# A change to a kernel

A Trainium2 kernel in raw Bass. Each change is traced through the code before it is run; then its result is given, and at the end why.

## The inputs

From the reference program:

~~~python
kernel_name = 'mk_recurrent_d2_jaxref_r8_273d60'
~~~

The reference program's inputs, by name, type and shape:

~~~text
L0_attn_x: float32 [2, 1024, 128]
L0_attn_w_qkv: float32 [128, 3072]
L0_attn_b_qkv: float32 [3072]
L0_attn_w_out: float32 [1024, 128]
L0_attn_b_out: float32 [128]
L0_ffn_router_w: float32 [128, 16]
L0_ffn_router_bias: float32 [16]
L0_ffn_expert_gate_w: float32 [15, 128, 64]
L0_ffn_expert_up_w: float32 [15, 128, 64]
L0_ffn_expert_down_w: float32 [15, 64, 128]
L0_ffn_conv_w: float32 [64, 128, 3]
L0_ffn_shared_up_w: float32 [128, 64]
L0_ffn_shared_down_w: float32 [64, 128]
L1_attn_gamma: float32 [128]
L1_attn_w_qkv: float32 [128, 3072]
L1_attn_w_out: float32 [1024, 128]
L1_ffn_w1_w: float32 [512, 128]
L1_ffn_w1_s: float32 [512]
L1_ffn_w2_w: float32 [512, 128]
L1_ffn_w2_s: float32 [512]
L1_ffn_h1_w: float32 [512, 512]
L1_ffn_h1_s: float32 [512]
L1_ffn_h2_w: float32 [512, 512]
L1_ffn_h2_s: float32 [512]
L1_ffn_w3_w: float32 [128, 512]
L1_ffn_w3_s: float32 [128]
~~~

## The kernel

This version passes the check below. Parts that the changes do not touch are left out, as marked.

~~~python
import math
from contextlib import ExitStack
import concourse.bass as bass
from concourse import mybir
F32 = mybir.dt.float32
F32R = mybir.dt.float32r
ACT = mybir.ActivationFunctionType
ALU = mybir.AluOpType
AX_X = mybir.AxisListType.X
P = 128
SEQS, LEN = 2, 1024
TOKENS = SEQS * LEN
CH = 512
CHUNKS = TOKENS // CH
HALVES = LEN // CH
HEADS, HD = 16, 64
PAIRS = HEADS // 2
STEPS = SEQS * PAIRS
KT = LEN // P
TT = CH // P
EXPERTS = 16
# ... lines 22 to 33 left out
LO = 32
KB = 1024
W_QK = 2 * P
W_V = W_QK + P
class Place:
    def __init__(self, nc, ctx, tag=""):
        self.nc, self.ctx, self.tag = nc, ctx, tag
    def sb(self, name, shape, dt=F32):
        return self.ctx.enter_context(self.nc.sbuf_tensor(self.tag + name, shape, dt))
    def ps(self, name, shape):
        return self.ctx.enter_context(self.nc.psum_tensor(self.tag + name, shape, F32))
    def sem(self, name):
        return self.ctx.enter_context(self.nc.semaphore(self.tag + name))
# ... lines 47 to 51 left out
        self.nc, self.at, self.tag = nc, -(-start // 32) * 32, tag
    def sb(self, name, shape, dt=F32):
        t = self.nc.alloc_sbuf_tensor_at(self.tag + name, shape, dt, offset=self.at)
        self.at += -(-4 * math.prod(shape[1:]) // 32) * 32
        return t
class Const:
    pass
def tile(t):
    return slice(t * P, t * P + P)
def load_queries(act, a, w, s_bq):
    for s in range(SEQS):
        rows = slice(HD * s, HD * s + HD)
# ... lines 64 to 66 left out
def load_keys(sp, a, w, s_bk):
    for s in range(SEQS):
        rows = slice(HD * s, HD * s + HD)
# ... lines 70 to 74 left out
def first_norm(nc, c, a, x, xn, eps, weights_t, moe_raw, moe_w, sel_raw, sel, w, room, at, banks,
# ... lines 76 to 96 left out
    norm, inverse = (room.sb(n, [P, 2, TT]) for n in ("norm", "inv"))
# ... lines 98 to 100 left out
        at.sem(n) for n in ("s_ident", "s_cols", "s_wq", "s_wo0", "s_mask0", "s_bq", "s_bk", "s_bv", "s_pos", "s_l", "s_raw"))
# ... lines 102 to 105 left out
        at.sem(n) for n in ("s_logits", "s_lg", "s_whi0", "s_parts", "s_route", "s_rex", "s_turn", "s_wt", "s_pad"))
# ... lines 107 to 109 left out
    PARTS = len(SPLIT)
# ... lines 111 to 114 left out
    def part(t, i):
        size = t.shape[1] // PARTS
# ... lines 117 to 209 left out
    def tensor(pe, i):
        if i not in MEAN and i != VAR and i not in SPREAD and i != LOGITS and i not in TURNED:
            return
        if i == 0:
            pe.wait_ge(s_cur, 1)
        elif i == 1:
            bank_free(pe, 0)
        else:
            pe.wait_ge(s_oc, 2 * (i - 2) + 1)
        if i in MEAN:
            for p in MEAN[i]:
                tensor_mean(pe, p, bank[p % 2])
        elif i == VAR:
            for p in (2, 3):
                tensor_var(pe, p, bank[0][:, p % 2 * TT:p % 2 * TT + TT])
        elif i in SPREAD:
            pe.wait_ge(s_rs, 3)
            tensor_spread(pe, SPREAD[i], bank[0])
        elif i == LOGITS:
            pe.wait_ge(s_l, 32)
            pe.wait_ge(s_cur, CHUNKS)
            tensor_logits(pe, range(ALL // 2))
        else:
            pe.wait_ge(s_route, ROUTE["lo"])
            k = TURNED[i]
            for t in range(TT):
                mm = pe.transpose(bank[0][:, tile(t)], cm[:, k * TT + t, :], c.ident[:, :])
            mm.then_inc(s_turn, 1)
# ... lines 238 to 249 left out
    def scalar_square(act, p):
# ... lines 251 to 253 left out
        act.activation(centred[:, p % 2, :], bank[p % 2], ACT.Copy).then_inc(s_cen, 1)
# ... lines 255 to 268 left out
    def scalar(act, i):
        if i in MEAN:
            for p in MEAN[i]:
                scalar_square(act, p)
        elif i == VAR:
            act.wait_ge(s_var, CHUNKS)
            act.activation(norm[:, :, :].rearrange("r p t -> r (p t)"), bank[0][:, 0:2 * TT], ACT.Sqrt, bias=eps[:, :])\
               .then_inc(s_sd, 1)
        elif i == LOGITS + 1:
            act.wait_ge(s_route, ROUTE["sh"])
            act.activation(ex[:, :, :], ex[:, :, :], ACT.Exp).then_inc(s_rex, 1)
        elif i in TURNED:
            k = TURNED[i]
            act.wait_ge(s_turn, k + 1)
            act.activation(weights_t[:, k, :], bank[0], ACT.Copy).then_inc(s_wt, 1)
# ... lines 284 to 294 left out
    def vector_inverse(dve, p):
        dve.wait_ge(s_sd, p + 1)
        dve.reciprocal(inverse[:, :, TILES[p]], norm[:, :, TILES[p]]).then_inc(s_rs, 1)
# ... lines 298 to 301 left out
    def vector_end(dve, i):
        if i == VAR:
            dve.wait_ge(s_sd, 3)
            dve.reciprocal(inverse[:, :, :], norm[:, :, :]).then_inc(s_rs, 1)
# ... lines 306 to 316 left out
    def vector(dve, i):
        if i == LOGITS + 1:
            dve.wait_ge(s_lg, 1)
            dve.reduce_max(top[:, :], lg[:, :, :], AX_X).then_inc(s_route, 1)
            dve.wait_ge(s_route, ROUTE["sh0"])
            dve.tensor_tensor(ex[:, :, :], lg[:, :, :], wide(top), ALU.subtract).then_inc(s_route, 1)
        elif i == LOGITS + 2:
            dve.wait_ge(s_rex, 1)
            dve.reduce_sum(sm[:, :], ex[:, :, :], AX_X).then_inc(s_route, 1)
            dve.wait_ge(s_route, ROUTE["sm"])
            dve.reciprocal(rsm[:, :], sm[:, :]).then_inc(s_route, 1)
# ... lines 328 to 333 left out
        elif i == LOGITS + 5:
            dve.reduce_sum(two[:, :], m8[:, :, 0:2], AX_X).then_inc(s_route, 1)
            dve.wait_ge(s_route, ROUTE["two"])
            dve.tensor_scalar(two_eps[:, :], two[:, :], 1e-6, None, ALU.add).then_inc(s_route, 1)
        elif i == LOGITS + 6:
            dve.wait_ge(s_route, ROUTE["two_eps"])
            dve.reciprocal(rtwo[:, :], two_eps[:, :]).then_inc(s_route, 1)
# ... lines 341 to 367 left out
    def gpsimd_begin(pool):
# ... lines 369 to 379 left out
        pool.tensor_tensor(less[:, :], c.ident[:, :], c.mean[:, :], ALU.subtract).then_inc(s_less, 1)
# ... lines 381 to 409 left out
def head_attention(nc, c, xn, w, f, room, at, banks, s_oc):
# ... lines 411 to 417 left out
    UNIT = 4
# ... lines 419 to 435 left out
    s_bvh = at.sem("s_bvh")
    o = room.sb("o", [P, G, SEQS, PAIRS, GROUPS])
    pj_ps = [banks[:, n, :].rearrange("r (h t) -> r h t", h=UNIT) for n in range(2)]
# ... lines 439 to 442 left out
    s_same = at.sem("s_same")
    s_pj, s_q, s_k, s_vo, s_kb = (at.sem(n) for n in ("s_pj", "s_q", "s_k", "s_vo", "s_kb"))
    s_wvhi, s_wvlo, s_xvhi, s_xvlo, s_vst = (at.sem(n) for n in ("s_wvhi", "s_wvlo", "s_xvhi", "s_xvlo", "s_vst"))
    s_vt = [at.sem(f"s_vt{i}") for i in range(2)]
    s_score, s_mul, s_red, s_wide, s_o = (at.sem(n) for n in ("s_score", "s_mul", "s_red", "s_wide", "s_o"))
    s_top, s_sub, s_ex, s_sum, s_rec, s_prob, s_pt, s_ptc, s_y, s_yc = (
        at.sem(n) for n in ("s_top", "s_sub", "s_ex", "s_sum", "s_rec", "s_prob", "s_pt", "s_ptc", "s_y", "s_yc"))
    def rows(seq):
        return slice(HD * seq, HD * seq + HD)
# ... lines 452 to 464 left out
    def wait_heads(engine):
        for sem in f.s_wkv:
            engine.wait_ge(sem, 16)
# ... lines 468 to 475 left out
    def tensor_project(pe, b, u):
# ... lines 477 to 491 left out
        if u >= 2 * QU:
# ... lines 493 to 501 left out
            pe.matmul(to, lo, w.wv_hi[:, heads, :], start=False, stop=True).then_inc(s_pj, 1)
# ... lines 503 to 512 left out
        mm.then_inc(s_pj, 1)
# ... lines 514 to 578 left out
    def tensor(pe, i):
        ahead = 1 if i == 0 else 0
        for b, u in units(i, range(ahead)):
            tensor_project(pe, b, u)
        tensor_scores(pe, i, 0)
        tensor_scores(pe, i, 1)
        for b, u in units(i, range(ahead, 2)):
            tensor_project(pe, b, u)
        for quarter in range(4):
            if i >= 2:
                tensor_out(pe, i - 2, quarter // 2, quarter % 2)
            for b, u in units(i, (2 + quarter,) if i % 2 else ((), (2, 3), (), (4, 5))[quarter]):
                tensor_project(pe, b, u)
        if i >= 1:
            tensor_turn(pe, i - 1)
        f.tensor(pe, i)
        if i >= 2:
            tensor_y(pe, i - 2)
        f.tensor_end(pe, i)
# ... lines 598 to 600 left out
    def vector_project(dve, b, u):
# ... lines 602 to 604 left out
        if u < 2 * QU:
# ... lines 606 to 609 left out
            dve.wait_ge(s_pj, n + 1)
            dve.tensor_tensor(k[b % 2][:, heads, :], pj_ps[n % 2][:, :, :], kb[:, heads, :], ALU.add).then_inc(s_k, 1)
# ... lines 612 to 617 left out
        dve.wait_ge(s_pj, n + 1)
# ... lines 619 to 626 left out
    def vector_reduce(dve, i, half):
# ... lines 628 to 631 left out
        dve.reduce_sum(by_group(sc[i % 2])[:, :, of, :],
                       sm[half][:, :, :, :].rearrange("r s g (h t) -> r s g h t", t=FEW), AX_X).then_inc(s_red, 1)
# ... lines 634 to 650 left out
    def vector(dve, i):
        n = i - 1
        ahead = 1 if i == 0 else 0
# ... lines 654 to 659 left out
        if 0 <= n:
            dve.wait_ge(s_ex, n + 1)
            dve.reduce_sum(total[n % 2][:, :, :], by_group(ex[n % 2]), AX_X).then_inc(s_sum, 1)
            dve.wait_ge(s_sum, n + 1)
            dve.reciprocal(rtotal[n % 2][:, :, :], total[n % 2][:, :, :]).then_inc(s_rec, 1)
# ... lines 665 to 673 left out
        dve.reduce_max(top[i % 2][:, :, :], by_group(sc[i % 2]), AX_X).then_inc(s_top, 1)
        f.vector(dve, i)
        f.vector_end(dve, i)
    def vector_last(dve):
# ... lines 678 to 682 left out
        dve.reduce_sum(total[n % 2][:, :, :], by_group(ex[n % 2]), AX_X).then_inc(s_sum, 1)
        dve.wait_ge(s_sum, n + 1)
        dve.reciprocal(rtotal[n % 2][:, :, :], total[n % 2][:, :, :]).then_inc(s_rec, 1)
# ... lines 686 to 689 left out
    def scalar_project(act, b, u):
# ... lines 691 to 697 left out
        act.wait_ge(s_pj, n + 1)
# ... lines 699 to 704 left out
    def scalar_tokens(act, b):
        wait_tokens(act, b)
        if b >= 2:
            act.wait_ge(s_pj, (b - 1) * UNITS)
# ... lines 709 to 711 left out
    def scalar_begin(act):
# ... lines 713 to 720 left out
        act.activation(w.wv_hi[:, :, :], w.wkv[:, :, HD:P], ACT.Copy).then_inc(s_wvhi, 1)
        act.wait_ge(f.s_bv, 16)
        act.activation(w.bv[:, :, :], w.bv_raw[:, :].rearrange("r (n h) -> r h n", h=HEADS), ACT.Copy).then_inc(s_bvh, 1)
        f.scalar_table(act)
    def scalar_out(act, n, r):
# ... lines 726 to 728 left out
        act.activation(o[:, r * G // 2:r * G // 2 + G // 2, :, :, :].rearrange("r t s p g -> r (t s p g)"),
                       o_ps[r][:, :, :, :].rearrange("r t s n -> r (t s n)"), ACT.Copy).then_inc(s_oc, 1)
# ... lines 731 to 733 left out
    def scalar_turned(act, n):
# ... lines 735 to 737 left out
        act.activation(pt[:, :, :, :, :].rearrange("r s l h t -> r (s l h t)"), p_ps, ACT.Copy).then_inc(s_ptc, 1)
    def scalar_y(act, n):
        act.wait_ge(s_y, n + 1)
        tokens = c.y[:, :].rearrange("r (s b o g t) -> r s b o g t", s=SEQS, t=G, g=GROUPS, o=BLK // TURN)
        act.activation(tokens[:, :, n // 2, n % 2, :, :].rearrange("r s g t -> r t s g"),
                       y_ps.rearrange("r s n -> r (s n)").rearrange("r (t s g) -> r t s g", s=SEQS, t=G),
                       ACT.Copy).then_inc(s_yc, 1)
    def scalar(act, i):
        if i >= 1:
            scalar_exp(act, i - 1)
        for b, u in units(i, (0, 1) if i % 2 else ()):
            scalar_project(act, b, u)
        if i % 2 and i // 2 + 1 < BLOCKS:
            scalar_tokens(act, i // 2 + 1)
        if i >= 2:
            scalar_out(act, i - 2, 0)
            scalar_out(act, i - 2, 1)
        for b, u in units(i, () if i % 2 else (4,)):
            scalar_project(act, b, u)
        if i >= 1:
            scalar_turned(act, i - 1)
        for b, u in units(i, () if i % 2 else (5,)):
            scalar_project(act, b, u)
        if i >= 2:
            scalar_y(act, i - 2)
        f.scalar(act, i)
    def gpsimd_keys(pool, b, j):
# ... lines 765 to 769 left out
        pool.tensor_tensor(kb[:, heads, :], w.pos[:, b * BLK:b * BLK + BLK].unsqueeze(1).to_broadcast([P, UNIT, BLK]),
                           w.bk[:, heads].unsqueeze(2).to_broadcast([P, UNIT, BLK]), ALU.add).then_inc(s_kb, 1)
# ... lines 772 to 781 left out
    def gpsimd_tokens(pool, b):
        pool.wait_ge(s_xvhi, b + 1)
        if b >= 2:
            pool.wait_ge(s_pj, (b - 1) * UNITS)
# ... lines 786 to 841 left out
def experts(nc, c, f, head, x, xn, xr, xr_hi, xr_lo, eps, weights_t, moe_w, sel, at, only, keep):
# ... lines 843 to 854 left out
    norm, inverse, rnorm, rclip, rinverse = (keep.sb(n, [P, TT]) for n in ("n1norm", "n1inv", "r1norm", "r1clip", "r1inv"))
    s_g, s_u, s_w, s_sg, s_su, s_h, s_hhi, s_hlo, s_y = (
        at.sem(n) for n in ("s_g", "s_u", "s_w", "s_sg", "s_su", "s_h", "s_hhi", "s_hlo", "s_y"))
    s_xhi, s_xlo, s_w8, s_own, s_sum, s_gate, s_gated, s_new = (
        at.sem(n) for n in ("s_xhi", "s_xlo", "s_w8", "s_own", "s_sum", "s_gate", "s_gated", "s_new"))
    s_mean, s_cen, s_sq, s_var, s_sd, s_rs, s_spread, s_xn = (
        at.sem(n) for n in ("s_mean", "s_cen", "s_sq", "s_var", "s_sd", "s_rs", "s_spread", "s_xn"))
    s_rsq, s_rvar, s_rsd, s_rclip, s_rrs, s_rspread, s_xr, s_xrhi, s_xrlo = (
        at.sem(n) for n in ("s_rsq", "s_rvar", "s_rsd", "s_rclip", "s_rrs", "s_rspread", "s_xr", "s_xrhi", "s_xrlo"))
    s_gcol = at.sem("s_gcol")
# ... lines 865 to 912 left out
    def scalar_norm(act, kn, name):
# ... lines 914 to 935 left out
        elif name == "xr_hi":
            act.wait_ge(s_xr, kn + 1)
            act.activation(xr_hi[:, kn, :], xr[:, kn, :], ACT.Copy).then_inc(s_xrhi, 1)
    def vector_norm(dve, kn, name):
# ... lines 940 to 953 left out
        elif name == "rs":
            dve.wait_ge(s_sd, kn + 1)
            dve.reciprocal(inverse[:, :], norm[:, :]).then_inc(s_rs, 1)
# ... lines 957 to 962 left out
        elif name == "rrs":
            dve.wait_ge(s_rclip, kn + 1)
            dve.reciprocal(rinverse[:, :], rclip[:, :]).then_inc(s_rrs, 1)
# ... lines 966 to 989 left out
        mm = product(g_ps[n % 2], "wg", e, k, now, True, e < EPAIRS - 1)
# ... lines 991 to 1006 left out
    def tensor(pe, n):
        k, e = n // EPAIRS, n % EPAIRS
        after_y = e == 0 and k
        if n < ALL:
            tensor_gates(pe, n)
            if not after_y:
                tensor_weights(pe, n)
        tensor_down(pe, n)
        if n < ALL and after_y:
            tensor_weights(pe, n)
        kn, names = norms(n)
        for name in names:
            tensor_norm(pe, kn, name)
        if n < ALL and e == EPAIRS - 1:
            pe.wait_ge(s_h, n)
            pe.matmul(w_ps[0], sel[:, EPAIRS * P:], weights_t[:, k, :], start=True, stop=True).then_inc(s_w8, 1)
# ... lines 1023 to 1039 left out
    def scalar_x(act):
        act.activation(x_hi[0][:, :], xn[:, 0, :], ACT.Copy).then_inc(s_xhi, 1)
    def scalar(act, n):
        k, e = n // EPAIRS, n % EPAIRS
        if n < ALL:
            if n >= 2:
                act.wait_ge(s_su, n - 1)
            act.wait_ge(s_g, n + 1)
            act.activation(sg[n % 2][:, :], g_ps[n % 2], ACT.Silu).then_inc(s_sg, 1)
        kn, names = norms(n)
        for name in names:
            if name in FIRST:
                scalar_norm(act, kn, name)
        t = n - 1
        if 0 <= t < ALL:
            r = t % RING
            if t >= RING:
                act.wait_ge(s_y, t - RING + 1)
            act.wait_ge(s_h, t + 1)
            act.activation(h_hi[r][:, :], h[r][:, :], ACT.Copy).then_inc(s_hhi, 1)
        if e == 3 and k + 1 < CHUNKS:
            if k >= 1:
                act.wait_ge(s_u, k * EPAIRS)
            act.activation(x_hi[(k + 1) % 2][:, :], xn[:, k + 1, :], ACT.Copy).then_inc(s_xhi, 1)
        if parts(n) is not None:
            scalar_norm(act, parts(n), "xr_hi")
        for name in names:
            if name in ROOTS:
                scalar_root_table(act)
            if name not in FIRST:
                scalar_norm(act, kn, name)
# ... lines 1071 to 1123 left out
def second_attention(nc, c, head, e, a, xr, xr_hi, xr_lo, early, pairs, late, at):
    s = Const()
    w_raw = early.sb("w_raw", [P, PAIRS, W_V])
    wo = early.sb("wo", [P, PAIRS, P])
    diag = early.sb("diag_all", [P, LEN])
    q_max = early.sb("q_max", [P, LEN], F32R)
# ... lines 1130 to 1135 stand in the diff
    q_hi, q_lo, k_hi, d_hi = ([place.sb(n, [P, size], F32R) for place in (pairs, late)]
                              for n, size in (("q_hi", LEN), ("q_lo", LEN), ("k_hi", LEN), ("d_hi", LEN - TWO)))
    d_all, d_lo = [], []
    for place in (pairs, late):
        d_all.append(Region(nc, place.at).sb("d_all", [P, LEN]))
        d_lo.append(place.sb("d_lo", [P, LEN], F32R))
    k_all = early.sb("k_all", [P, LEN - TWO])
# ... lines 1143 to 1145 left out
    acc = late.sb("acc", [P, HALVES, 2, CH])
    o_sum, rden, o_n = (late.sb(n, [P, HALVES, CH]) for n in ("o_sum", "rden", "o_n"))
    st_ps, mx_ps, o_ps, pj_ps = at.banks(("st_ps", [P, 2, 2, CH]), ("mx_ps", [P, 2, CH]), ("o_ps", [P, CH]),
                                         ("pj_ps", [P, CH]))
    s_fill, s_rowfill, s_w, s_wo, s_whi, s_wlo = (
        at.sem(n) for n in ("s_fill", "s_rowfill", "s_w1", "s_wo", "s_whi1", "s_wlo"))
# ... lines 1152 to 1171 stand in the diff
    LAST = CHUNKS - 1
    NORMS_AT = {(0, 0): ("mean",), (0, 1): ("cen", "sq"), (0, 2): ("var", "sd"), (0, 3): ("rs", "spread"),
                (0, 4): ("xn", "rsq", "rvar", "rsd"), (0, 6): ("rclip", "rrs"), (0, 7): ("rspread",),
# ... lines 1175 to 1180 left out
    def after(m, b):
        if b not in AFTER:
            return None
        q = m + AHEAD[AFTER[b]]
        return (q, AFTER[b]) if 0 <= q < STEPS else None
# ... lines 1186 to 1224 left out
    count_of = {turn: n + 1 for n, turn in enumerate([t for t in turns if t[1][0] != "norm"])}
    def half_of(half):
        return slice(half * CH, half * CH + CH)
    def rows(h):
        return slice(HD * h, HD * h + HD)
    def chunk(q, half):
        return q // PAIRS * HALVES + half
    def sync(sp):
        sp.wait_ge(head.s_yc, head.TURNS)
        for p in range(PAIRS):
            sp.dma_start(w_raw[:, p, :], a["w1"][p, :, :]).then_inc(s_w, 16)
# ... lines 1236 to 1245 left out
    def unit_out(pe, q, u):
# ... lines 1247 to 1256 left out
        elif u[0] == "v":
            pe.wait_ge(s_v, 2 * q + u[1] + 1)
        elif u[0] == "den":
            pe.wait_ge(s_den, 2 * q + u[1] + 1)
        elif u[0] == "out":
            pe.wait_ge(s_out, 2 * q + u[1] + 1)
# ... lines 1263 to 1270 left out
    def tensor_unit(pe, q, u):
        p = q % PAIRS
# ... lines 1273 to 1283 left out
        if u[0] == "qk":
            _, t, half = u
            if u == QK[0] and q < PAIRS:
                pe.wait_ge(s_wlo, q + 1)
            if u == QK[0] and q % PAIRS == 0:
# ... lines 1289 to 1293 left out
        elif u[0] == "v":
            for i in range(TT):
                for h in range(2):
                    mm = pe.matmul(to[rows(h), tile(i)], xr[:, chunk(q, u[1]), i * P + h * HD:i * P + h * HD + HD],
                                   w_raw[:, p, W_QK:W_V], start=True, stop=True, skip_group_check=True)
        elif u[0] == "tr":
            pe.wait_ge(s_row, 2 * q + u[1] + 1)
            for h in range(2):
# ... lines 1302 to 1311 stand in the diff
            if q == 0 and half == 0:
                pe.wait_ge(s_wo, 16 * (2 + PAIRS))
            pe.wait_ge(s_on, 2 * q + half + 1)
            for h in range(2):
                mm = pe.matmul(pj_ps[rows(h), :], wo[:, p, rows(h)], o_n[:, half, :], start=True, stop=True,
                               skip_group_check=True)
        mm.then_inc(s_first if q == 0 and u in QK[:2] else s_pj, 1)
    def maxima_banks(q, n):
        if q == 0 and early_bank(n) is not None:
            return [st_ps[:, early_bank(n), h, :] for h in range(2)]
        if second_there(q, n):
            return [mx_ps[:, 0, :], pj_ps[:, :]]
# ... lines 1324 to 1326 left out
    def tensor_maxima(pe, q, n):
# ... lines 1328 to 1344 left out
        else:
            pe.wait_ge(s_mxr, all_out[q, n] - (2 if apart(q, n) else 1))
            m, b = batch_of(q, n)
            was = divmod(BATCHES * m + b - 1, BATCHES)
            if n % 2 and three(*was) and before(*was):
                unit_out(pe, *before(*was))
        to = maxima_banks(q, n)
        for h in range(2):
            mm = pe.matmul(to[h], q_hi[q % 2][rows(h), tile(i)], k_hi[q % 2][rows(h), half_of(keys)],
# ... lines 1354 to 1356 left out
        half, j = slot // KT, slot % KT
# ... lines 1358 to 1383 left out
    def tensor_outputs(pe, m, slot):
        half, j = slot // KT, slot % KT
        if slot == 0:
            pe.wait_ge(s_v, 2 * m + 2)
        if j == 0:
            if m or half:
                pe.wait_ge(s_osum, 2 * m + half)
# ... lines 1391 to 1423 left out
    def tensor(pe, m, b):
        first, second = maximum(m, b, 0), maximum(m, b, 1)
        begin = (m, b) == (0, 0)
        if first and not begin:
            tensor_maxima(pe, *first)
        if m < STEPS:
            if begin:
                pe.wait_ge(s_fill, 2)
            tensor_scores(pe, m, 2 * b)
            if begin:
                pe.wait_ge(s_mxr, 10)
            tensor_scores(pe, m, 2 * b + 1)
        if second and not begin:
            tensor_maxima(pe, *second)
        if before(m, b):
            tensor_unit(pe, *before(m, b))
        last = 16 * m + 2 * b - 2
        if 0 <= last < 16 * STEPS:
            tensor_outputs(pe, last // 16, last % 16)
            tensor_outputs(pe, last // 16, last % 16 + 1)
        if after(m, b):
            tensor_unit(pe, *after(m, b))
        for q, u in norm_at(m, b):
            if u[1] != "mean":
                bank_free(pe, turn_of[q, u])
            e.tensor_norm(pe, LAST, u[1])
    def scalar_split(act, p):
        act.wait_ge(s_w, 16 * PAIRS)
        act.activation(w_hi[:, p, :], w_raw[:, p, 0:W_QK], ACT.Copy).then_inc(s_whi, 1)
    def unit_bank(q, u):
# ... lines 1454 to 1457 left out
        return mx_ps[:, 1, :] if aside(q, u) else pj_ps[:, :]
    def scalar_unit(act, q, u):
        if u[0] == "qk":
# ... lines 1461 to 1465 left out
            else:
                act.wait_ge(s_pj, count_of[q, u])
            if t == 0:
                act.activation(q_hi[q % 2][:, half_of(half)], unit_bank(q, u), ACT.Copy).then_inc(s_qhi, 1)
                return
            act.activation(k_hi[q % 2][:, half_of(half)], unit_bank(q, u), ACT.Copy).then_inc(s_khi, 1)
            if q and half == 0:
                act.wait_ge(s_d, 2 * q)
            size = TWO if half else CH
            if q == 0 and half:
                act.activation(d_all[0][:, LEN - TWO:], unit_bank(q, u)[:, TWO:], ACT.Copy)
            act.activation(k_all[:, half * CH:half * CH + size], unit_bank(q, u)[:, 0:size], ACT.Copy).then_inc(s_kall, 1)
        elif u[0] == "v":
            if u[1] == 0 and q >= 2:
                act.wait_ge(s_pv, 16 * (q - 1))
            act.wait_ge(s_pj, count_of[q, u])
            act.activation(v_cur[:, q % 2, TT * u[1]:TT * u[1] + TT, :],
# ... lines 1483 to 1492 stand in the diff
    def scalar_keep(act, q, half):
        if q:
            act.wait_ge(s_on, 2 * (q - 1) + half + 1)
        act.wait_ge(s_pv, 16 * q + KT * (half + 1))
        act.activation(o_sum[:, half, :], o_ps[:, :], ACT.Copy).then_inc(s_osum, 1)
    def scalar_begin(act):
        scalar_unit(act, 0, QK[0])
        scalar_unit(act, 0, QK[1])
        act.activation(q_raw, unit_bank(0, QK[1]), ACT.Copy).then_inc(s_qraw, 1)
# ... lines 1502 to 1509 left out
    def scalar(act, m, b):
        if m < STEPS:
            for slot in (2 * b, 2 * b + 1):
                n = 16 * m + slot
                act.wait_ge(s_st, n + 1)
                if n >= RING:
                    old = n - RING
                    act.wait_ge(s_pv, old + 1)
                    act.wait_ge(s_acc, ADDS * (old // 16) + 7 * (old % 16 // KT) + max(1, old % KT))
                act.activation(prob[:, n % RING, :, :], st_ps[:, slot % 2, :, :], ACT.Exp, scale=SCALE).then_inc(s_exp, 1)
        names = NORMS_AT.get((m, b), ())
        for name in names:
            if name not in ROOTS:
                e.scalar_norm(act, LAST, name)
        if b == 5 and m + 1 < STEPS:
            scalar_differences(act, m + 1)
        if before(m, b):
            scalar_unit(act, *before(m, b))
        roots = [name for name in names if name in ROOTS]
        if roots:
            e.scalar_root_table(act)
        if b == 4 and m < STEPS:
            scalar_keep(act, m, 0)
        if b == 0 and m >= 1:
            scalar_keep(act, m - 1, 1)
        if after(m, b):
            scalar_unit(act, *after(m, b))
        for name in roots:
            e.scalar_norm(act, LAST, name)
    def vector_start(dve):
# ... lines 1540 to 1545 stand in the diff
    def vector_low(dve, q, u):
        _, t, half = u
        whole = unit_bank(q, u)
        if t == 0:
# ... lines 1550 to 1559 left out
    def vector_spread_max(dve, q, u):
        half = u[1]
        dve.wait_ge(s_pj, count_of[q, u])
        dve.tensor_tensor(q_max[:, half_of(half)].rearrange("p (i n) -> p i n", i=TT),
                          unit_bank(q, u)[:, 0:P].unsqueeze(1).to_broadcast([P, TT, P]),
                          diag[:, half_of(half)].rearrange("p (i n) -> p i n", i=TT), ALU.mult).then_inc(s_max, 1)
    def vector_add_out(dve, q, u):
        half = u[1]
        if q % PAIRS:
            dve.wait_ge(s_out, 2 * (q - 1) + half + 1)
        dve.wait_ge(s_pj, count_of[q, u])
        y = c.y[:, q // PAIRS * LEN + half * CH:q // PAIRS * LEN + half * CH + CH]
        if q % PAIRS:
            dve.tensor_tensor(y, pj_ps[:, :], y, ALU.add).then_inc(s_out, 1)
        else:
            dve.tensor_copy(y, pj_ps[:, :]).then_inc(s_out, 1)
    def vector_maxima(dve, q, n):
        i, keys = MX[n]
        dve.wait_ge(s_mx, 16 * q + n + 1)
        if apart(q, n):
            for h in range(2):
                dve.reduce_max(mx_part[:, h, i, keys:keys + 1], maxima_banks(q, n)[h], AX_X).then_inc(s_mxr, 1)
        else:
            both = st_ps[:, early_bank(n), :, :] if q == 0 and early_bank(n) is not None else mx_ps[:, :, :]
            dve.reduce_max(mx_part[:, :, i, keys:keys + 1], both, AX_X).then_inc(s_mxr, 1)
        if n in (7, 15):
            first = 0 if n == 7 else TT
# ... lines 1587 to 1606 stand in the diff
        vector_maxima(dve, 0, 0)
        vector_maxima(dve, 0, 1)
        vector_maxima(dve, 0, 2)
        vector_maxima(dve, 0, 3)
        for n in range(4, 9):
            vector_maxima(dve, 0, n)
        dve.wait_ge(s_wo, 16 * (2 + PAIRS))
# ... lines 1614 to 1620 left out
    def vector(dve, m, b):
        first, second = (maximum(m, b, i) if m or b else None for i in range(2))
        if first:
            vector_maxima(dve, *first)
        was = (m, b - 1) if b else (m - 1, BATCHES - 1)
        if after(*was) and AFTER[was[1]][0] == "out":
# ... lines 1627 to 1633 stand in the diff
        if at_b and at_b[1][0] == "tr":
            vector_spread_max(dve, *at_b)
        if at_b and at_b[1][0] == "qk":
            vector_low(dve, *at_b)
        if b == 1 and m >= 1:
# ... lines 1639 to 1644 stand in the diff
        pool.memset(minus[:, :].bitcast(F32), -1.0).then_inc(s_fill, 1)
    def gpsimd_begin(pool):
        pool.wait_ge(s_kall, 1)
        pool.tensor_tensor(d_lo[0][:, 0:TWO], k_all[:, 0:TWO], k_hi[0][:, 0:TWO].bitcast(F32), ALU.subtract)
# ... lines 1649 to 1659 left out
    def gpsimd(pool, m, slot):
        half, j = slot // KT, slot % KT
# ... lines 1662 to 1665 left out
        if j == 0:
            return
        new, total = prob[:, (16 * m + slot) % RING, :, :], acc[:, half, :, :]
# ... lines 1669 to 1675 stand in the diff
        pool.wait_ge(s_exp, 16 * m + slot + 1)
        pool.tensor_tensor(total, old, new, ALU.add).then_inc(s_acc, 1)
    s.BATCHES = BATCHES
# ... lines 1679 to 1682 left out
    s.s_pj, s.s_st, s.s_exp, s.s_mxr, s.s_pv, s.s_acc = s_pj, s_st, s_exp, s_mxr, s_pv, s_acc
    s.s_osum, s.s_out = s_osum, s_out
    s.V_END, s.V_HALF = count_of[STEPS - 1, ("v", 1)], count_of[PAIRS - 1, ("v", 1)]
    s.ADDS_END, s.MXR_END = ADDS * STEPS, MXR_END
    return s
def last_network(nc, c, e, t2, a, x, xn, out, raw, at, token_places, weight_place, pair_place, raw_place, late_place):
# ... lines 1689 to 1697 left out
    act_hi, act_lo = ([[place.sb(f"act{i}{m}{part}", [P, CH], F32R) for m in range(HT)]
                       for i, place in enumerate((first, late_place, late_place))]
                      for part, first in (("hi", pair_place), ("lo", raw_place)))
# ... lines 1701 to 1703 left out
    BANKS = 7
    bank = at.banks(*((f"bank{i}", [P, CH]) for i in range(BANKS + 1)))
    s_raw, s_hi_w, s_lo_w, s_lo_v = at.sem("s_raw2"), at.sem("s_hi_w"), at.sem("s_lo_w"), at.sem("s_lo_v")
    s_full = [at.sem(f"s_full{i}") for i in range(BANKS)]
    s_sg, s_t, s_a, s_hi, s_hi_a, s_lo = (at.sem(n) for n in ("s_sgm", "s_t", "s_a", "s_him", "s_hi_a", "s_lom"))
    s_xhi, s_xlo, s_last, s_gate, s_mul, s_fin, s_store = (
        at.sem(n) for n in ("s_xhim", "s_xlom", "s_last", "s_gatem", "s_mul", "s_fin", "s_store"))
    tiles = [(n, t) for n in ("m1", "m2", "h1", "h2", "m3") for t in range(raw[n].shape[1])]
    cut_by = {n: max(i for i, (of, _) in enumerate(tiles) if of == n) + 1 for n in raw}
# ... lines 1713 to 1715 left out
    def use(k, layer, m, second=0):
# ... lines 1717 to 1741 left out
    def bank_free(pe, b, n):
        if n == 0:
# ... lines 1744 to 1747 left out
            else:
                pe.wait_ge(t2.s_osum, 2 * STEPS)
            return
        k, layer, m, second = used((n - 1) * BANKS + b)
        if layer:
            pe.wait_ge(s_a, k * 2 * HT + (layer - 1) * HT + m + 1)
# ... lines 1754 to 1771 left out
    def tensor_hidden(pe, k, layer, m):
# ... lines 1773 to 1775 left out
        for j in range(HT):
            if k == 0 and m == 0 and j == 0:
                split(pe, w)
            if m == 0:
                pe.wait_ge(s_lo, whole_no(k, layer - 1, j) + 1)
            mm = product(pe, bank[b], w, j, tile(m), act_hi[layer - 1][j], act_lo[layer - 1][j], j == 0, j == HT - 1)
        mm.then_inc(s_full[b], 1)
    PARTS = [[slice(0, CH)]] * (CHUNKS - 1) + [[slice(0, CH // 2), slice(CH // 2, CH)]]
# ... lines 1784 to 1786 left out
    def tensor_last(pe, k):
        if k == 0:
            split(pe, "m3")
            pe.wait_ge(t2.s_out, 2 * STEPS)
# ... lines 1791 to 1803 left out
    def scalar_split(act, i):
        n, t = tiles[i]
        if i == 0:
            act.wait_ge(s_raw, 16 * len(raw))
            act.wait_ge(t2.s_pj, t2.V_HALF)
        if i == EARLY:
            act.wait_ge(t2.s_pj, t2.V_END)
        act.activation(w_hi[n][t][:, :], raw[n][:, t, :], ACT.Copy).then_inc(s_hi_w, 1)
# ... lines 1812 to 1821 left out
    def scalar_cut(act, k, m):
# ... lines 1823 to 1826 left out
        act.activation(act_hi[0][m][:, :], whole[whole_no(k, 0, m) % RING][:, :], ACT.Copy).then_inc(s_hi, 1)
# ... lines 1828 to 1837 left out
    def scalar_hidden(act, k, layer, m):
# ... lines 1839 to 1842 left out
        act.activation(whole[w_no % RING][:, :], bank[b][:, :], ACT.Gelu, scale=col(1 + layer, m)).then_inc(s_a, 1)
# ... lines 1844 to 1849 left out
    def vector_x(dve, k):
        if k == 0:
            dve.wait_ge(t2.s_pj, t2.V_END)
# ... lines 1853 to 1878 left out
    def vector_hidden(dve, k, layer, m):
        w_no = whole_no(k, layer, m)
        if m == 0 and layer == 1:
            if k:
                b, n = use(k - 1, 2, HT - 1)
                dve.wait_ge(s_full[b], n + 1)
            else:
                dve.wait_ge(t2.s_pv, 16 * STEPS)
                dve.wait_ge(t2.s_acc, t2.ADDS_END)
        if k and m == 0 and layer == 2:
            dve.wait_ge(s_last, k)
        dve.wait_ge(s_a, k * 2 * HT + (layer - 1) * HT + m + 1)
        hi = act_hi[layer][m]
        dve.tensor_copy(hi[:, :], whole[w_no % RING][:, :]).then_inc(s_hi_a, 1)
        dve.wait_ge(s_hi_a, k * 2 * HT + (layer - 1) * HT + m + 1)
        dve.tensor_tensor(act_lo[layer][m][:, :], whole[w_no % RING][:, :], hi[:, :].bitcast(F32), ALU.subtract)\
           .then_inc(s_lo, 1)
# ... lines 1896 to 1910 left out
    s.vector_x, s.vector_first, s.vector_hidden, s.vector_last = vector_x, vector_first, vector_hidden, vector_last
    return s
def two_layers(nc, a, out):
    with ExitStack() as ctx:
        at = Place(nc, ctx)
        c = Const()
        c.ident = at.sb("ident", [P, P])
        c.ones = at.sb("ones", [P, P])
# ... lines 1919 to 1940 left out
        for n, size in MOE_W.items():
# ... lines 1942 to 1947 left out
        HEAD = room.at
        room = Region(nc, HEAD, "ha_")
        banks, = at.banks(("ha_banks", [P, 8, CH]))
        s_oc = at.sem("ha_s_oc")
# ... lines 1952 to 1955 left out
        only = Region(nc, HEAD)
        keep = Region(nc, HEAD + 41 * KB)
        pairs = Region(nc, HEAD + 56 * KB)
        early = Region(nc, HEAD + 91 * KB)
        late = Region(nc, FIRST)
        e = experts(nc, c, first, head, x, xn, xr, xr_hi, xr_lo, eps, weights_t, moe_w, sel, at, only, keep)
        t2 = second_attention(nc, c, head, e, a, xr, xr_hi, xr_lo, early, pairs, late, at)
# ... lines 1963 to 1966 left out
        end = last_network(nc, c, e, t2, a, x, xn, out, raw, at, token_places, Region(nc, WEIGHTS), Region(nc, HEAD + 56 * KB),
                           Region(nc, HEAD + 91 * KB), Region(nc, FIRST))
        BATCHES, TURNS = t2.BATCHES, head.TURNS
# ... lines 1970 to 1973 left out
        def splits_at(m, b):
            if m == END:
                return [end.EARLY + 2 * b, end.EARLY + 2 * b + 1] if b < SPLIT_END else []
            return [m - PAIRS] if b == 4 and 0 <= m - PAIRS < end.EARLY else []
        with nc.Block() as block:
# ... lines 1979 to 1986 left out
            def _(pe):
# ... lines 1988 to 2014 left out
                for m in range(STEPS):
                    for b in range(BATCHES):
                        t2.tensor(pe, m, b)
# ... lines 2018 to 2024 stand in the diff
                end.tensor_hidden(pe, 0, 1, 2)
                end.tensor_hidden(pe, 0, 1, 3)
                end.tensor_hidden(pe, 0, 2, 0)
                t2.tensor(pe, STEPS, 7)
                for k in range(CHUNKS):
# ... lines 2030 to 2033 left out
                    for layer in (1, 2):
                        for m in range(HT):
                            if (k, layer) != (0, 1) and (k, layer, m) != (0, 2, 0):
                                end.tensor_hidden(pe, k, layer, m)
                end.tensor_last(pe, CHUNKS - 1)
            @block.scalar
            def _(act):
# ... lines 2041 to 2057 left out
                for n in range(3, e.ALL):
                    e.scalar(act, n)
                    if SPLIT <= n < SPLIT + PAIRS:
# ... lines 2061 to 2066 left out
                            end.scalar_split(act, i)
                end.scalar_table(act, ACT.Silu)
                t2.scalar(act, STEPS, 0)
# ... lines 2070 to 2076 stand in the diff
                            end.scalar_first(act, k, m)
                        end.scalar_last(act, k - 1)
                        end.scalar_table(act, ACT.Gelu)
                    for layer in (1, 2):
                        for m in range(HT):
                            end.scalar_hidden(act, k, layer, m)
                    end.scalar_table(act, ACT.Silu)
                end.scalar_last(act, CHUNKS - 1)
            @block.vector
            def _(dve):
                first.vector_begin(dve)
                head.vector_begin(dve)
                for i in range(TURNS - 1):
# ... lines 2090 to 2093 left out
                for n in range(e.ALL):
# ... lines 2095 to 2097 left out
                    if SPLIT <= n < SPLIT + PAIRS:
# ... lines 2099 to 2108 left out
                for m in range(HT):
                    end.vector_first(dve, 0, m)
                t2.vector(dve, STEPS, 1)
                end.vector_x(dve, 1)
                end.vector_hidden(dve, 0, 1, 0)
                t2.vector(dve, STEPS, 2)
                t2.vector(dve, STEPS, 3)
                end.vector_hidden(dve, 0, 1, 1)
                t2.vector(dve, STEPS, 4)
                end.vector_hidden(dve, 0, 1, 2)
                t2.vector(dve, STEPS, 5)
                end.vector_hidden(dve, 0, 1, 3)
                end.vector_hidden(dve, 0, 2, 0)
                t2.vector(dve, STEPS + 1, 0)
                for k in range(CHUNKS):
# ... lines 2124 to 2129 left out
                    for layer in (1, 2):
                        for m in range(HT):
                            if (k, layer) != (0, 1) and (k, layer, m) != (0, 2, 0):
                                end.vector_hidden(dve, k, layer, m)
# ... lines 2134 to 2157 left out
def kernel(**inputs):
# ... lines 2159 to 2203 left out
    for e in range(EXPERTS):
        rows = [e, LO + e] if e < EXPERTS - 1 else [EXPERTS]
# ... lines 2206 to 2226 left out
~~~

## The check

Each version is built for the chip and then run in the instruction-level simulator with its race detector on. The run must end, and the outputs must be finite and agree with the reference within bounds. A version can fail by a data race, a semaphore race, a deadlock, NaN or inf, wrong values, a read of memory that it has not written, or a refusal by the build. The simulator fills memory that was never written with NaN and refuses most reads of bytes that still belong to an earlier tile.

## Change 1, to the kernel above

~~~diff
--- before.py
+++ after.py
@@ -1130,6 +1130,9 @@
     minus = early.sb("minus", [P, P], F32R)
     mx_part = early.sb("mx_part", [P, 2, KT, 2])
     mx_row = early.sb("mx_row", [P, 2, HD])
+    LANES, DEN = 32, CH // 32
+    lanes, den_part, den_rcp = (early.sb(n, [P, size]) for n, size in (("lanes", HD), ("den_part", 2 * DEN), ("den_rcp", DEN)))
+    den_out = early.sb("den_out", [P, DEN])
     w_hi, w_lo = (pairs.sb(n, [P, PAIRS, W_QK], F32R) for n in ("w_hi", "w_lo"))
     q_raw = e.res[:, :]
     TWO = 2 * P
@@ -1152,20 +1155,21 @@
     s_pj, s_first = at.sem("s_pj"), at.sem("s_first")
     s_st, s_exp, s_acc, s_pv = (at.sem(n) for n in ("s_st", "s_exp", "s_acc", "s_pv"))
     s_mx, s_mxr, s_row, s_max = (at.sem(n) for n in ("s_mx", "s_mxr", "s_row", "s_max"))
-    s_v, s_den, s_osum, s_rcp, s_on, s_out = (
-        at.sem(n) for n in ("s_v", "s_den", "s_osum", "s_rcp", "s_on", "s_out"))
+    s_v, s_den, s_turns, s_osum, s_on, s_out = (
+        at.sem(n) for n in ("s_v", "s_den", "s_turns", "s_osum", "s_on", "s_out"))
     s_qhi, s_lo, s_khi, s_kall, s_d = (at.sem(n) for n in ("s_qhi", "s_lo", "s_khi", "s_kall", "s_d"))
     s_qraw = at.sem("s_qraw")
     s_dhi, s_dlo = (at.sem(n) for n in ("s_dhi", "s_dlo"))
     BATCHES = 8
     ADDS = 14
-    RCPS = 4
-    INVERT = {6: (0, 0, 0), 7: (0, 1, 0), 0: (0, 2, -1), 1: (0, 3, -1),
-              2: (1, 0, -1), 3: (1, 1, -1), 4: (1, 2, -1), 5: (1, 3, -1)}
+    DEN_STEPS = {name: n + 1 for n, name in enumerate(("turned", "summed", "inverse", "back"))}
+    def den_done(q, half, name):
+        return len(DEN_STEPS) * (2 * q + half) + DEN_STEPS[name]
+    DEN_TURN, DEN_SUM, DEN_BACK = {0: (1, -1), 4: (0, 0)}, {2: (1, -1), 6: (0, 0)}, {3: (1, -1), 7: (0, 0)}
     QK = (("qk", 1, 0), ("qk", 0, 0), ("qk", 0, 1), ("qk", 1, 1))
     SLOT_CUT = 12
     BEFORE = (QK[0], QK[1], QK[2], ("tr", 1), QK[3], ("v", 0), ("v", 1), ("tr", 0))
-    AFTER = {1: ("den", 1), 3: ("out", 0), 5: ("den", 0), 7: ("out", 1)}
+    AFTER = {2: ("den", 1), 3: ("out", 0), 6: ("den", 0), 7: ("out", 1)}
     AHEAD = {**{u: 1 for u in QK}, ("v", 0): 1, ("v", 1): 1, ("tr", 0): 1, ("tr", 1): 0, ("den", 0): 0,
              ("den", 1): -1, ("out", 0): -1, ("out", 1): -1}
     MX = [(i, keys) for first in (0, TT) for keys in range(2) for i in range(first, first + TT)]
@@ -1302,10 +1306,11 @@
                 mm = pe.matmul(to[rows(h), 0:P], mx_row[:, h, :], c.ident[:, :], start=True, stop=True,
                                skip_group_check=True)
         elif u[0] == "den":
-            half = u[1]
-            pe.wait_ge(s_acc, ADDS * q + 7 * (half + 1))
+            if q == 0 and u[1] == 0:
+                pe.wait_ge(s_rowfill, 4)
+            pe.wait_ge(s_turns, den_done(q, u[1], "summed"))
             for h in range(2):
-                mm = pe.matmul(pj_ps[rows(h), :], c.ones[:, 0:HD], acc[:, half, h, :],
+                mm = pe.matmul(pj_ps[rows(h), 0:DEN], lanes[:, :], den_part[:, h * DEN:h * DEN + DEN],
                                start=True, stop=True, skip_group_check=True)
         else:
             half = u[1]
@@ -1483,10 +1488,11 @@
                            unit_bank(q, u).rearrange("p (t n) -> p t n", t=TT), ACT.Copy).then_inc(s_v, 1)
         elif u[0] == "den":
             half = u[1]
-            if q:
-                act.wait_ge(s_on, 2 * (q - 1) + half + 1)
+            if q or half:
+                was = 2 * q + half - 1
+                act.wait_ge(s_turns, den_done(was // 2, was % 2, "inverse"))
             act.wait_ge(s_pj, count_of[q, u])
-            act.activation(rden[:, half, :], pj_ps[:, :], ACT.Copy).then_inc(s_den, 1)
+            act.activation(den_out[:, :], pj_ps[:, 0:DEN], ACT.Copy).then_inc(s_den, 1)
     def scalar_differences(act, q):
         act.wait_ge(s_d, 2 * q + 2)
         act.activation(d_hi[q % 2][:, :], d_all[q % 2][:, TWO:], ACT.Copy).then_inc(s_dhi, 1)
@@ -1540,6 +1546,9 @@
         dve.wait_ge(head.s_yc, head.TURNS)
         dve.memset(mx_row[:, :, :], 0.0).then_inc(s_rowfill, 1)
         dve.memset(mx_part[:, :, :, :], 0.0).then_inc(s_rowfill, 1)
+        for h in range(2):
+            dve.reduce_sum(lanes[:, h * LANES:h * LANES + LANES], c.ident[:, :].rearrange("p (n r) -> p r n", r=LANES), AX_X)\
+               .then_inc(s_rowfill, 1)
     def vector_split(dve, p):
         dve.wait_ge(s_whi, p + 1)
         dve.tensor_tensor(w_lo[:, p, :], w_raw[:, p, 0:W_QK], w_hi[:, p, :].bitcast(F32), ALU.subtract).then_inc(s_wlo, 1)
@@ -1587,20 +1596,40 @@
             dve.wait_ge(s_mxr, all_out[q, n])
             dve.reduce_max(mx_row[:, :, first:first + TT], mx_part[:, :, first:first + TT, :], AX_X)\
                .then_inc(s_row, 1)
-    def vector_invert(dve, m, b):
-        half, n, ahead = INVERT[b]
-        q = m + ahead
-        if not 0 <= q < STEPS:
-            return
-        if n == 0:
-            dve.wait_ge(s_den, 2 * q + half + 1)
-        part = rden[:, half, tile(n)]
-        dve.reciprocal(part, part).then_inc(s_rcp, 1)
+    def den_at(places, m, b):
+        if b not in places:
+            return None
+        half, ahead = places[b]
+        return (m + ahead, half) if 0 <= m + ahead < STEPS else None
+    def vector_den_turn(dve, q, half):
+        if q or half:
+            was = 2 * q + half - 1
+            dve.wait_ge(s_turns, den_done(was // 2, was % 2, "summed"))
+        else:
+            dve.wait_ge(s_wlo, PAIRS)
+        dve.wait_ge(s_acc, ADDS * q + 7 * (half + 1))
+        dve.transpose(w_raw[:, :, 0:P], acc[:, half, :, :].rearrange("p h n -> p (h n)").rearrange("p (c n) -> p c n", n=P))\
+           .then_inc(s_turns, 1)
+    def vector_den_sum(dve, q, half):
+        dve.wait_ge(s_turns, den_done(q, half, "turned"))
+        if q or half:
+            dve.wait_ge(s_pj, count_of[(q, ("den", 0)) if half else (q - 1, ("den", 1))])
+        dve.reduce_sum(den_part[:, :].rearrange("p (c n) -> p c n", c=PAIRS),
+                       w_raw[:, :, 0:P].rearrange("p c (n r) -> p c n r", r=LANES), AX_X)\
+           .then_inc(s_turns, 1)
+    def vector_den_back(dve, q, half):
+        dve.wait_ge(s_den, 2 * q + half + 1)
+        if q:
+            dve.wait_ge(s_on, 2 * (q - 1) + half + 1)
+        dve.reciprocal(den_rcp[:, :], den_out[:, :]).then_inc(s_turns, 1)
+        dve.wait_ge(s_turns, den_done(q, half, "inverse"))
+        dve.transpose(rden[:, half, :].rearrange("p (n r) -> p n r", r=LANES),
+                      den_rcp[:, :].unsqueeze(2).to_broadcast([P, DEN, LANES])).then_inc(s_turns, 1)
     def vector_normalize(dve, q, half):
         if q:
             dve.wait_ge(s_pj, count_of[q - 1, ("out", half)])
         dve.wait_ge(s_osum, 2 * q + half + 1)
-        dve.wait_ge(s_rcp, RCPS * (2 * q + half + 1))
+        dve.wait_ge(s_turns, den_done(q, half, "back"))
         dve.tensor_tensor(o_n[:, half, :], o_sum[:, half, :], rden[:, half, :], ALU.mult).then_inc(s_on, 1)
     def vector_begin(dve):
         dve.wait_ge(s_rowfill, 2)
@@ -1627,7 +1656,8 @@
             vector_add_out(dve, *after(*was))
         for name in NORMS_AT.get((m, b), ()):
             e.vector_norm(dve, LAST, name)
-        vector_invert(dve, m, b)
+        if den_at(DEN_SUM, m, b):
+            vector_den_sum(dve, *den_at(DEN_SUM, m, b))
         at_b = before(m, b)
         if second:
             vector_maxima(dve, *second)
@@ -1639,6 +1669,10 @@
             vector_normalize(dve, m - 1, 0)
         if b == 5 and m >= 1:
             vector_normalize(dve, m - 1, 1)
+        if den_at(DEN_BACK, m, b):
+            vector_den_back(dve, *den_at(DEN_BACK, m, b))
+        if den_at(DEN_TURN, m, b):
+            vector_den_turn(dve, *den_at(DEN_TURN, m, b))
     def gpsimd_start(pool):
         pool.wait_ge(head.s_yc, head.TURNS)
         pool.memset(diag[:, :], 0.0).then_inc(s_fill, 1)
@@ -1669,7 +1703,7 @@
         if j == 1:
             old = prob[:, (16 * m + slot - 1) % RING, :, :]
             if m:
-                pool.wait_ge(s_pj, count_of[m - 1, ("den", half)])
+                pool.wait_ge(s_turns, den_done(m - 1, half, "turned"))
         else:
             old = total
             pool.wait_ge(s_acc, ADDS * m + 7 * half + j - 1)
@@ -2018,7 +2052,7 @@
                 t2.tensor(pe, STEPS, 0)
                 for m in range(HT):
                     end.tensor_first(pe, 0, m)
-                t2.tensor(pe, STEPS, 1)
+                t2.tensor(pe, STEPS, 2)
                 end.tensor_hidden(pe, 0, 1, 0)
                 end.tensor_hidden(pe, 0, 1, 1)
                 t2.tensor(pe, STEPS, 3)
@@ -2070,7 +2104,7 @@
                 for m in range(HT):
                     end.scalar_first(act, 0, m)
                 end.scalar_table(act, ACT.Gelu)
-                t2.scalar(act, STEPS, 1)
+                t2.scalar(act, STEPS, 2)
                 for k in range(CHUNKS):
                     if k:
                         for m in range(HT):
~~~

### Trace

1. Diff hunk by hunk.
- Early allocations: adds `lanes` [128,64], `den_part` [128,32], `den_rcp` [128,16] and `den_out` [128,16], all in `early`.
- Semaphores and tables: `s_rcp` becomes `s_turns`. `INVERT` becomes `DEN_TURN`, `DEN_SUM`, `DEN_BACK`. `("den", 1)` moves from b=1 to b=2 and `("den", 0)` from b=5 to b=6.
- PE den unit: `lanes` by `den_part` into `pj_ps[rows(h), 0:16]`, behind `s_turns` instead of `s_acc`.
- ACT den unit: copies 16 columns to `den_out`.
- DVE start: two reduces into `lanes`, with `s_rowfill` now reaching 4.
- DVE helpers: turn of `acc` into `w_raw[:, :, 0:P]`, sum into `den_part`, reciprocal, turn back into `rden`; normalize waits on "back".
- DVE `vector`: calls of sum, back and turn at their batches.
- Pool: the reuse of `acc` waits on "turned" instead of the den `s_pj` count.
- Block: PE `t2.tensor(pe, STEPS, 1)` becomes `STEPS, 2`; ACT `t2.scalar(act, STEPS, 1)` becomes `STEPS, 2`. The DVE list is not in the diff.

2. Arithmetic of the new route. The turn takes 1024 columns (2 heads by 512) as 32 blocks of 32. Within partition group a, block n gives out[32a+r, 32n+s] = acc[32a+s, 32n+r]. The sum over the innermost 32 gives `den_part[32a+r, n]`, the sum over 32 partitions of `acc` for query 32n+r; columns 0 to 15 are head 0 and 16 to 31 head 1. `lanes[p, j]` is 1 where p mod 32 equals j mod 32, since `c.ident` is regrouped as (n r) and summed over n. The matmul adds the four groups, so row 64h+j, column n holds the denominator of query 32n + j mod 32. Turning back the broadcast reciprocal gives every row of a 32-group the value for column 32n+s. The values and shapes are right.

3. Operands. The PE operands are 128 by 64 and 128 by 16 fp32, in SBUF, with output partitions starting at 0 and 64. The Trainium skill says that the Vector engine's transpose works on 32×32 blocks, SBUF to SBUF, which is how it is used. It does not state the access-pattern rank that the builder accepts. The growth of `early` is 256+128+64+64 = 512 bytes per partition.

4. Does the first turn destroy weights still needed by the splits? `dve.wait_ge(s_wlo, PAIRS)` requires 8 vector splits. Each waits for `s_whi`, so the ACT reads are done too. The printed `v` unit reads only columns `W_QK:W_V`, untouched by `0:P`. That closes on those lines; the `qk` unit's body is partly left out.

5. Steady trips. For q=0, half 0: the turn at (0,4) waits `s_acc` 7, making `s_turns` 1. The sum at (0,6) waits 1 and makes 2. PE at (0,6) waits `den_done(0,0,"summed")` = 2. ACT copies, and DVE at (0,7) waits `s_den` 1, then makes 3 and 4. Half 1: turn at (1,0) to 5, sum at (1,2) to 6, PE den at (1,2) waits 6, back at (1,3) to 8. Normalize of half 0 precedes b=5 and that of half 1 is at b=5, both after their "back". For q=7 the same order starts from 56. Within a batch the DVE sum stands before second maxima, while PE waits for it at the end of its batch, so nothing in this rhythm blocks.

6. Reuse hazards. The next sum waits for the previous den's `s_pj` count before overwriting `den_part`. ACT waits for "inverse" before overwriting `den_out`. The back step waits `s_on` of the previous q before overwriting `rden`. The pool's write of `acc` waits for "turned", which is the only reader of `acc` left outside the pool. `lanes` is covered by `pe.wait_ge(s_rowfill, 4)`.

7. The tail, m = STEPS = 16. `after(16, 2)` gives q = 16-1 = 15, so PE `t2.tensor(pe, STEPS, 2)` issues den (15, 1), waiting `s_turns` for `den_done(15, 1, "summed")` = 4*31+2 = 126. The increment to 126 comes from `vector_den_sum(dve, 15, 1)`, placed by `DEN_SUM` {2: (1,-1)} in `t2.vector(dve, STEPS, 2)`. Does DVE reach that call?

8. DVE program order in the tail: `vector_first` for four m, `t2.vector(dve, STEPS, 1)`, `end.vector_x(dve, 1)`, `end.vector_hidden(dve, 0, 1, 0)`, and only then `t2.vector(dve, STEPS, 2)`. `vector_hidden(0,1,0)` executes `dve.wait_ge(s_a, k * 2 * HT + (layer - 1) * HT + m + 1)`, which is `s_a` >= 1.

9. Who raises `s_a`? The Gelu in `scalar_hidden`. On ACT the first such call stands in the `for k` loop, after `t2.scalar(act, STEPS, 2)`. That call runs den (15,1) and executes `act.wait_ge(s_pj, count_of[q, u])`, so it needs PE's den matmul. On PE, `tensor_hidden(pe, 0, 1, 0)`, the product which that Gelu reads, also stands after `t2.tensor(pe, STEPS, 2)`.

10. The ring is closed: PE at (16,2) waits `s_turns` 126 from DVE; DVE is held at `s_a` 1 before that increment; ACT is held at `s_pj` for the PE den. `s_turns` stands at 125 after the turn at (16,0). Before the change den (15,1) waited on `s_acc`, a pool count, so DVE was not in the ring. Semaphore waits on each queue hold what follows, so no schedule avoids this.

11. A second place: `act_lo[0]` is allocated from `raw_place`, `Region(nc, HEAD + 91 * KB)`, the same start as `early`, whose first tensor is `w_raw` (12 KiB). Its four 2 KiB tiles would lie over `w_raw` while the turned data of (15,1) is live from (16,0) to (16,2). The lines that write `act_lo[0]`, and any earlier allocation in that place, are left out, so whether the detector would speak there first is open.

12. Weighing. The wait ring in the tail is certain from printed lines. The `w_raw` overlap could give a race or wrong denominators, but it rests partly on unseen lines. The forecast is that the kernel stops in the tail, with PE, ACT and DVE waiting on each other.

Verdict before the run: it deadlocks (chance of passing: 3 in 100).

### Result

The version failed with a data race.

~~~text
RaceCondition: Single-core race (core 0)
WRITE(w_raw_160) without proper synchronization with prior op WRITE(sgm0_245) which is Activation instruction #835, but this WRITE is only synchronized with Activation instructions through #832.
Prior Instruction I-10787 : ACT Activation wait:S[s_full0]>=1 out=[dt.float32@sgm0_245_set:[[512, 128], [1, 512]]] in=[dt.float32@bank0_set:[[512, 128], [1, 512]], 0, dt.float32@cols_set+2:[[20, 128], [1, 1]], 0] func=ActivationFunctionType.Silu  update:S[s_sgm]++1
Current Instruction I-13361 : DVE StreamTranspose wait:S[s_acc]>=224 out=[dt.float32@w_raw_160_set:[[3072, 128], [384, 8], [1, 128]]] in=[dt.float32@acc_188_set+1024:[[2048, 128], [1, 1024]]]  update:S[s_turns]++1
~~~

## Trying a fix

The current instruction is the turn of (15, 1): `s_acc>=224` is 14*16, and input offset 1024 is half 1 of `acc`. Its output is `w_raw`. The prior write is the first Silu of `scalar_first`, into `sgm0`, so the message places `sgm0` over `w_raw`; its allocation is left out. Step 11 suspected this place but named only `act_lo[0]`. Before the change `w_raw` was dead after the last `v` unit; the new `dve.transpose` revives it until the sum at (16, 2). The turned data needs bytes free until then. `acc[:, half]` has that lifetime and size, and each 32×32 block returns to its own bytes; the pool must then wait for "summed". Step 10's ring would still stop the tail, so, with the PE and ACT orders kept, the last sum must precede `vector_hidden(0, 1, 0)`.

~~~diff
--- before.py
+++ after.py
@@ -1609,5 +1609,6 @@
             dve.wait_ge(s_wlo, PAIRS)
         dve.wait_ge(s_acc, ADDS * q + 7 * (half + 1))
-        dve.transpose(w_raw[:, :, 0:P], acc[:, half, :, :].rearrange("p h n -> p (h n)").rearrange("p (c n) -> p c n", n=P))\
+        turned = acc[:, half, :, :].rearrange("p h n -> p (h n)").rearrange("p (c n) -> p c n", n=P)
+        dve.transpose(turned, turned)\
            .then_inc(s_turns, 1)
     def vector_den_sum(dve, q, half):
@@ -1616,5 +1617,5 @@
             dve.wait_ge(s_pj, count_of[(q, ("den", 0)) if half else (q - 1, ("den", 1))])
         dve.reduce_sum(den_part[:, :].rearrange("p (c n) -> p c n", c=PAIRS),
-                       w_raw[:, :, 0:P].rearrange("p c (n r) -> p c n r", r=LANES), AX_X)\
+                       acc[:, half, :, :].rearrange("p h n -> p (h n)").rearrange("p (c n r) -> p c n r", c=PAIRS, r=LANES), AX_X)\
            .then_inc(s_turns, 1)
     def vector_den_back(dve, q, half):
@@ -1704,5 +1705,5 @@
             old = prob[:, (16 * m + slot - 1) % RING, :, :]
             if m:
-                pool.wait_ge(s_turns, den_done(m - 1, half, "turned"))
+                pool.wait_ge(s_turns, den_done(m - 1, half, "summed"))
         else:
             old = total
@@ -2144,7 +2145,7 @@
                     end.vector_first(dve, 0, m)
                 t2.vector(dve, STEPS, 1)
+                t2.vector(dve, STEPS, 2)
                 end.vector_x(dve, 1)
                 end.vector_hidden(dve, 0, 1, 0)
-                t2.vector(dve, STEPS, 2)
                 t2.vector(dve, STEPS, 3)
                 end.vector_hidden(dve, 0, 1, 1)
~~~

No turn touches `w_raw` now, and PE receives `s_turns` 126 before DVE waits for `s_a`. The pool's stronger wait is met in time: half 1 is summed at b=2, and its next first add belongs to slot 9, in b=4. The remaining risks are the in-place transpose, whose handling by the simulator is not shown, and a left-out tile of the last network over `den_part` or `den_out`. Both look smaller than the faults removed, so a pass is likely. Chance of passing: 77 in 100.

The patched version stopped with an error in the simulator.

~~~text
RuntimeError: this transposing instruction writes a block's results over that block's input or a later one's, which is refused. Write the output to bytes that the input does not cover.
~~~

### A second try, on top of the first

The first cause holds, but its patch fell short: the data left `w_raw`, yet the simulator refuses a transposing instruction from SBUF to SBUF whose results land on their own block's input, and `dve.transpose(turned, turned)` does exactly that. The turned data needs 4 KiB outside `acc` and outside bytes that the last network reuses. Two dead halves supply it. Half 0 is live from b=4 to b=6, half 1 from b=0 to b=2. `rden[:, half]` is last read at b=1 or b=5 and refilled at b=7 or b=3. `o_n[:, half]` is last read by PE's `out` at b=3 or b=7 and refilled at b=1 or b=5. Each head takes one, after the `out` count, so `DEN_STEPS` grows to six. The pool may wait for "turned" again, because outside the pool the turns alone read `acc`.

~~~diff
--- before.py
+++ after.py
@@ -1163,5 +1163,5 @@
     BATCHES = 8
     ADDS = 14
-    DEN_STEPS = {name: n + 1 for n, name in enumerate(("turned", "summed", "inverse", "back"))}
+    DEN_STEPS = {name: n + 1 for n, name in enumerate(("turned0", "turned", "summed0", "summed", "inverse", "back"))}
     def den_done(q, half, name):
         return len(DEN_STEPS) * (2 * q + half) + DEN_STEPS[name]
@@ -1602,21 +1602,19 @@
         half, ahead = places[b]
         return (m + ahead, half) if 0 <= m + ahead < STEPS else None
+    def den_turned(half, h):
+        return (rden, o_n)[h][:, half, :].rearrange("p (n r) -> p n r", r=LANES)
     def vector_den_turn(dve, q, half):
-        if q or half:
-            was = 2 * q + half - 1
-            dve.wait_ge(s_turns, den_done(was // 2, was % 2, "summed"))
-        else:
-            dve.wait_ge(s_wlo, PAIRS)
+        if q:
+            dve.wait_ge(s_pj, count_of[q - 1, ("out", half)])
         dve.wait_ge(s_acc, ADDS * q + 7 * (half + 1))
-        turned = acc[:, half, :, :].rearrange("p h n -> p (h n)").rearrange("p (c n) -> p c n", n=P)
-        dve.transpose(turned, turned)\
-           .then_inc(s_turns, 1)
+        for h in range(2):
+            dve.transpose(den_turned(half, h), acc[:, half, h, :].rearrange("p (n r) -> p n r", r=LANES))\
+               .then_inc(s_turns, 1)
     def vector_den_sum(dve, q, half):
         dve.wait_ge(s_turns, den_done(q, half, "turned"))
         if q or half:
             dve.wait_ge(s_pj, count_of[(q, ("den", 0)) if half else (q - 1, ("den", 1))])
-        dve.reduce_sum(den_part[:, :].rearrange("p (c n) -> p c n", c=PAIRS),
-                       acc[:, half, :, :].rearrange("p h n -> p (h n)").rearrange("p (c n r) -> p c n r", c=PAIRS, r=LANES), AX_X)\
-           .then_inc(s_turns, 1)
+        for h in range(2):
+            dve.reduce_sum(den_part[:, h * DEN:h * DEN + DEN], den_turned(half, h), AX_X).then_inc(s_turns, 1)
     def vector_den_back(dve, q, half):
         dve.wait_ge(s_den, 2 * q + half + 1)
@@ -1705,5 +1703,5 @@
             old = prob[:, (16 * m + slot - 1) % RING, :, :]
             if m:
-                pool.wait_ge(s_turns, den_done(m - 1, half, "summed"))
+                pool.wait_ge(s_turns, den_done(m - 1, half, "turned"))
         else:
             old = total
~~~

Input and output are now separate tensors, and neither `rden` nor `o_n` holds live data between turn and sum. The new `s_pj` wait adds no ring: `vector_add_out` waits for the same count earlier in the same batch. The count reaches 6*32 = 192, and all thresholds follow from `den_done`. The earlier first writes to `late` bytes and left-out tiles over `den_part` remain open risks, with the reordered tail still unproved. A pass is more likely than not. Chance of passing: 76 in 100.

The patched version passed the check.

The pass confirms that turning into `rden` and `o_n` cures the race and the refusal (not run on a chip). The patch keeps the denominator route, but gives up the single turn and sum, which become two each, and ties each turn from q=1 to the `out` count of q-1. The moved `t2.vector(dve, STEPS, 2)` was not run alone, so the wait ring of step 10 stays a reading of printed lines. The second try asked too much when it wanted bytes that the last network does not reuse: `late` and that network's `late_place` both start at `FIRST`, so `rden` and `o_n` may be reused later. What counts is that each half's scratch use ends before that half's own normalize and `out`, in a life that these buffers had before the change.

## Why change 1 failed

Scratch borrowed from an old buffer must be dead again before the next tenant of its bytes may start. Before the change the last printed reads of `w_raw` were those of the "v" units, and `act.wait_ge(t2.s_pj, t2.V_END)` waits for their end. The turns of q=15 fall after that point. That `sgm0` relied on this end is inferred, because its allocation and the body of `scalar_first` are left out.

In the simulator a transposing instruction from SBUF to SBUF also needs output bytes outside the input of the block it writes and of later blocks; this stopped the first try, not change 1.

The Trainium skill's architecture overview says engines run in parallel and unsynchronised access to one memory is a real hazard. A chip could corrupt the Silu's result or the denominators (not run).

The trace in hindsight. Step 4 asked only whether the first turn destroys weights, and step 6 listed reuse hazards without the end of `w_raw`'s life. Step 11 did reach the shared base and the live span, suspected `act_lo[0]` instead of `sgm0`, then left the matter open. The printed ACT list puts the `end.scalar_first(act, 0, m)` calls before `t2.scalar(act, STEPS, 2)`, where ACT first waits on the denominator of (15, 1), so no printed wait holds those calls behind the turn at (16, 0).

Step 12 then ranked the wait ring first, and its forecast was wrong. On the DVE queue the turn at (16, 0) precedes the wait for `s_a` that closes the ring, and the race detector stops at that turn.

The patched version lacks the ring: DVE runs `t2.vector(dve, STEPS, 2)` before `end.vector_hidden(dve, 0, 1, 0)`, so the last sum no longer stands behind the wait for `s_a`.

To carry over. When a change borrows an old buffer as scratch, find the release point that later tenants of the same address wait for, and check that the last trip's new write and read come before it, or make those tenants wait for that read. Rank that against a deadlock by asking whether both accesses run before their queues reach the waits that block them.
